# A change to a kernel

A Trainium2 kernel in raw Bass. Each change is traced through the code before it is run; then its result is given, and at the end why.

## The inputs

From the reference program:

~~~python
kernel_name = 'mk_conv_attn_hybrid_d2_conv_nchw256_r2_53d833'
~~~

The reference program's inputs, by name, type and shape:

~~~text
x: float32 [4, 128, 32, 32]
L0_conv_theta_w: float32 [64, 128]
L0_conv_phi_w: float32 [64, 128]
L0_conv_proj_w: float32 [128, 128]
L1_attn_Wk: float32 [128, 128]
L1_attn_bk: float32 [128]
L1_attn_Wq: float32 [128, 128]
L1_attn_bq: float32 [128]
L1_attn_Wv: float32 [128, 128]
L1_attn_bv: float32 [128]
L1_ffn_Wg: float32 [128, 8]
L1_ffn_bg: float32 [8]
L1_ffn_W1: float32 [8, 128, 512]
L1_ffn_b1: float32 [8, 512]
L1_ffn_W2: float32 [8, 512, 128]
L1_ffn_b2: float32 [8, 128]
~~~

## The kernel

This version passes the check below. Parts that the changes do not touch are left out, as marked.

~~~python
import math
from contextlib import ExitStack
import concourse.bass as bass
from concourse import mybir
F32 = mybir.dt.float32
F16 = mybir.dt.float16
BF16 = mybir.dt.bfloat16
I32 = mybir.dt.int32
U32 = mybir.dt.uint32
ALU = mybir.AluOpType
ACT = mybir.ActivationFunctionType
AX = mybir.AxisListType
# ... lines 13 to 15 left out
T = S // P
TT = B * T
PAIRS = T // 2
# ... lines 19 to 32 left out
CAP = TT * P + TR
CT = CAP // TR
MT = TT * P // TR
FIRST = 8
SECOND = 8
REST = TT * P * 2 // TR + E - FIRST - SECOND
NT = TT * P * 2 // TR + E - 1
# ... lines 40 to 44 left out
def build(nc, x, theta_w, phi_w, proj_w, Wk, bk, Wq, bq, Wv, bv, Wg, bg, W1, b1, W2, b2, out):
    ds = bass.ds
    with ExitStack() as ctx:
# ... lines 48 to 56 left out
        TOK = sb("TOK", [P, TT, P], F32)
        ZZ = sb("ZZ", [P, TT, ROW], F16)
# ... lines 59 to 116 left out
        WT = sb("WT", [P, 2, TT], F32)
# ... lines 118 to 160 left out
        ybuf = nc.dram_tensor("ybuf", [2 * TT * P + PADS * TR, P], F32, kind="Internal").ap()
# ... lines 162 to 207 left out
        z_split = sem("z_split")
# ... lines 209 to 311 left out
        def _(sp):
# ... lines 313 to 355 left out
            def pads():
                sp.wait_ge(pad_ready, 1)
                for e in range(E):
                    r = sp.value_load(padrow[0:1, e:e + 1], min_val=e * CAP, max_val=e * CAP + TT * P)
# ... lines 360 to 409 left out
        def _(pool):
# ... lines 411 to 417 left out
            iot(ZN[:, :, 0], [[2 * P, TT]], base=0, channel_multiplier=2).then_inc(iotas, 1)
            nc.gpsimd.memset(padid[:, :, :, 1], 2 * E).then_inc(iotas, 1)
            iot(padid[:, :, :, 0], [[TR, PADS], [P, 2]], base=2 * TT * P - 1, channel_multiplier=1) \
# ... lines 421 to 444 left out
            pool.wait_ge(pick_zero, 1)
            for r in (0, 32):
                k = slice(r, r + E)
                nc.gpsimd.tensor_copy(pick[k], ident32[k, k].unsqueeze(2).to_broadcast([E, E, P])) \
                    .then_inc(picks_made, 1)
                pool.wait_ge(picks_made, r // 32 + 1)
            def scatter(t):
                for q in range(2):
                    nc.gpsimd.indirect_dma_start(
                        out=zbuf, out_offset=bass.IndirectOffsetOnAxis(ap=posi[:, q, t:t + 1], axis=0),
                        in_=ZZ[:, t, :], in_offset=None).then_inc(scattered[t // T], 16)
            for s in STEPS:
                u, a, _, _ = roles(s)
                before = pair_before(s)
                if s >= UNITS or (u is None and a is None and before is None):
                    continue
                def normalise(a_, i):
                    n = i + (PAIRS * a_ + 1)
                    t = ds(i * 2 + T * (a_ % B), 2)
                    k = ds(i * 2, 2)
                    def wide(r, first=0):
                        return r.unsqueeze(2).to_broadcast([P, 2, P - first])
                    pool.wait_ge(mv_ready, 2 * i + (T * a_ + 2))
                    nc.gpsimd.tensor_tensor(ZC[:], TOK[:, t, :], wide(mv[:, a_ % 2, k, 0]), ALU.subtract) \
                        .then_inc(zc_ready, 1)
                    pool.wait_ge(zc_ready, n)
                    pool.wait_ge(newton, i * 3 + (3 * PAIRS * a_ + 3))
                    nc.gpsimd.tensor_tensor(ZZ[:, t, 1:P], ZC[:, :, 1:P], wide(rstd[:, a_ % 2, k], 1), ALU.mult)
                    nc.gpsimd.tensor_tensor(Z[:, :, 1:P], ZC[:, :, 1:P], wide(rstd[:, a_ % 2, k], 1), ALU.mult).then_inc(zh_ready, 1)
                def split_last(i):
                    pool.wait_ge(z_ready, i + 1)
                    t = T * (a % B) + 2 * i
                    nc.gpsimd.tensor_tensor(ZZ[:, t:t + 2, P + 1:2 * P], (Z, ZC)[i % 2][:, :, 1:P], ZZ[:, t:t + 2, 1:P],
                                            ALU.subtract).then_inc(z_split, 1)
                def split(a_, i):
                    pool.wait_ge(zh_ready, i + (PAIRS * a_ + 1))
                    t = ds(i * 2 + T * (a_ % B), 2)
                    nc.gpsimd.tensor_tensor(ZZ[:, t, P + 1:2 * P], Z[:, :, 1:P], ZZ[:, t, 1:P], ALU.subtract) \
                        .then_inc(z_split, 1)
                def e_low(w, i):
                    pool.wait_ge(sc_free, second_half(i + PAIRS * w, 1) + 2)
                    c = slice(HALF, S)
                    nc.gpsimd.tensor_tensor(EL[:, w % 2, ds(i * 2, 2), c], E32h[1], EH[:, w % 2, ds(i * 2, 2), c],
                                            ALU.subtract).then_inc(e32_free[1], 1)
                def pair(i, before):
                    if before is not None:
                        normalise(*before)
                        split(*before)
                    late = late_pair(u, a, i)
                    if late is not None:
                        e_low(*late)
                if s < UNITS - 1:
                    def low_weights(i):
                        pool.wait_ge(wexp_scaled, i + 1)
                        c = ds(i * S, S)
                        nc.gpsimd.tensor_tensor(W1L[:, c], Xw[:, c], W1H[:, c], ALU.subtract).then_inc(wexp_lo, 1)
                    if s == 3:
                        pool.wait_ge(w1_in, 16 * (2 + E))
                        for t in W10b:
                            nc.gpsimd.memset(t[0:1, :], 0.0).then_inc(w1_zeroed, 1)
                        pool.wait_ge(w1_zeroed, 2)
                    def expert_rows(i):
                        c = slice(i * S, (i + 1) * S)
                        nc.gpsimd.tensor_tensor(Xw[:, c], Xw[:, c], W10b[i // 2][:, i % 2 * S:(i % 2 + 1) * S],
                                                ALU.subtract).then_inc(w1_augmented, 1)
                    pair(0, before)
                    if s == 3:
                        expert_rows(0)
                    if s == 5:
                        low_weights(0)
                    if s == 3:
                        for i in range(1, PAIRS):
                            pair(i, (a, i - 1))
                            expert_rows(i)
                        continue
                    with pool.Fori(1, PAIRS) as i:
                        pair(i, None if a is None else (a, i - 1))
                        if s == 5:
                            low_weights(i)
                else:
# ... lines 525 to 536 stand in the diff
            def put(j):
                b = j % Y_BUFS
                pool.wait_ge(y_ready, j + 1)
                for q in range(2):
                    nc.gpsimd.indirect_dma_start(
                        out=ybuf, out_offset=bass.IndirectOffsetOnAxis(ap=yid[:, b, q:q + 1], axis=0),
                        in_=y32[:, b, q, :], in_offset=None).then_inc(y_out[b], 16)
            for j in range(NT):
                put(j)
        @block.tensor
        def _(pe):
            def mm(o, w, r, start, stop):
                return nc.tensor.matmul(o, w, r, start=start, stop=stop)
            pe.wait_ge(const_ready, 2)
            pe.wait_ge(w_in, 16 * 3)
            nc.tensor.transpose(SC[:, 0, 0:P], W32[:, 0, :], ident32[:])
            nc.tensor.transpose(SC[:, 0, P:2 * P], W32[:, 1, :], ident32[:]).then_inc(wt_full, 1)
            for s in STEPS:
                u, a, m, v = roles(s)
                n_mx = mx_pairs(s)
                def residual_stream():
                    pe.wait_ge(x_in[v], 16)
                    pe.wait_ge(mx_free, n_mx)
                    for t in range(T):
                        last = nc.tensor.transpose(MX[:, t * P:(t + 1) * P], X[:, v, t * P:(t + 1) * P], ident32[:])
                    last.then_inc(mx_full, 1)
                lay = None if v is None else 0 if v < B else 1
                if v == B:
                    pe.wait_ge(w_ready, 3)
                def transposes(i):
                    bank, _ = product(v, "rows")
                    o_ = rows_product()
                    pe.wait_ge(pr_free[bank], used(v, "rows", i) + 1)
                    pe.wait_ge(z_split, i + (PAIRS * (v - B) + 2))
                    for h in range(2):
                        for q in range(2):
                            t = i * 2 + (T * (v % B) + q)
                            at = h * 256 + q * P
                            last = mm(o_[:, at:at + P], ZZ[:, ds(t, 1), h * P:(h + 1) * P], ident16[:], True, True)
                    last.then_inc(pr_full[bank], 1)
                def stream():
                    return (KH[:, v % 3], KL[:, v % 3]) if lay else (X16h, X16l)
                def values(i):
                    bank, o = product(v, "values")
                    pe.wait_ge(pr_free[bank], used(v, "values", i) + 1)
                    if lay:
                        pe.wait_ge(pr_free[0], used(v, "rows", i) + 2)
                    xh, xl = stream()
                    for q in range(2):
                        c = i * 256 + q * P
                        o_ = o[:, q * P:(q + 1) * P]
                        mm(o_, xh[:, ds(c, P)], W16[:, lay, 2, 0, :], True, False)
                        mm(o_, xh[:, ds(c, P)], W16[:, lay, 2, 1, :], False, False)
                        last = mm(o_, xl[:, ds(c, P)], W16[:, lay, 2, 0, :], False, True)
                    last.then_inc(pr_full[bank], 1)
                def projected(name, i):
                    bank, o_ = product(v, name)
                    j = 0 if name == "queries" else 1
                    pe.wait_ge(pr_free[bank], used(v, name, i) + 1)
                    xh, xl = stream()
                    mm(o_, W16[:, lay, j, 0, :], xh[:, ds(i * 256, 256)], True, False)
                    mm(o_, W16[:, lay, j, 0, :], xl[:, ds(i * 256, 256)], False, False)
                    last = mm(o_, W16[:, lay, j, 1, :], xh[:, ds(i * 256, 256)], False, True)
                    last.then_inc(pr_full[bank], 1)
                def maxima(i, p):
                    pe.wait_ge(mx_free, i * 2 + (n_mx + p + 1))
                    for h in range(2):
                        last = mm(MX[:, h * HALF:(h + 1) * HALF], QH[:, m % 3, ds(i * 256 + p * P, P)],
                                  KH[:, m % 3, h * HALF:(h + 1) * HALF], True, True)
                    last.then_inc(mx_full, 1)
                def scores(x, i, p, h):
                    w = x % 3
                    n = i + PAIRS * x
                    kh = KH[:, w, ds(i * 256 + p * P, P)]
                    kl = KL[:, w, ds(i * 256 + p * P, P)]
                    if h == 0:
                        pe.wait_ge(sc_free, p + 1 if x == 0 and isinstance(i, int) and i == 0 else first_half(n, p))
                    else:
                        pe.wait_ge(sc_free, second_half(n, p))
                    c = slice(h * HALF, (h + 1) * HALF)
# ... lines 617 to 656 left out
                def rows_whole():
                    for h in range(2):
# ... lines 659 to 661 left out
                        for t in range(h * PAIRS, (h + 1) * PAIRS):
                            if t % 2 == 0:
                                pe.wait_ge(z_split, t // 2 + (PAIRS * (v - B) + 2))
# ... lines 665 to 684 left out
                def pair(i, first, second=False, rest=False):
# ... lines 686 to 732 left out
                if s == UNITS - 1:
                    for i in range(PAIRS):
                        pair(i, i == 0, i == 1, i >= 2)
                    continue
                pair(0, True)
                if s == UNITS:
                    rows_whole()
                    rank(1)
                    pair(1, False, second=True)
                    logits_whole()
                    pair(2, False, rest=True)
                    rank(2)
                    pair(3, False, rest=True)
# ... lines 746 to 750 left out
                pair(1, False, second=True)
# ... lines 752 to 754 left out
                with pe.Fori(2, PAIRS) as i:
                    pair(i, False, rest=True)
# ... lines 757 to 853 left out
        def _(act):
# ... lines 855 to 874 left out
            for s in STEPS:
# ... lines 876 to 931 left out
                def pair(i, before, first=False):
                    late = late_pair(u, a, i)
                    if u is not None:
                        exponentials(u, i, 0, 0)
                    if first and v is not None and v < B:
                        residual_stream()
                        high_x()
                    if v is not None and v >= B:
                        transposed(i)
                    if u is not None:
                        exponentials(u, i, 1, 0)
                    if before is not None:
                        rstds(*before)
                    if late is not None:
                        exponentials(*late, 0, 1)
                    if v is not None and v < UNITS:
                        values(i)
                    if late is not None:
                        exponentials(*late, 1, 1)
                    if v is not None and v < UNITS:
                        projected("queries", i)
                    if v is not None and v < B:
                        projected("keys", i)
                    if s == 4:
                        first_weights(i)
# ... lines 957 to 960 left out
                def normalise(a_, i):
                    n = PAIRS * (a_ - UNITS + 2) + i
                    act.wait_ge(shifted, n + 1)
                    act.wait_ge(z_split, PAIRS * a_ + i + (1 if n == 0 else 0))
# ... lines 965 to 981 left out
                if s == UNITS - 1:
                    pair(0, before, True)
                    for i in range(1, PAIRS):
                        pair(i, (a, i - 1))
# ... lines 986 to 1011 left out
                pair(0, before, True)
                if s == 0:
                    later_weights()
                    pair(1, None)
                    gram_high()
                with act.Fori(2 if s == 0 else 1, PAIRS) as i:
                    pair(i, None if a is None else (a, i - 1))
# ... lines 1019 to 1046 left out
        def _(dve):
# ... lines 1048 to 1068 left out
            nc.vector.memset(rstd[:], 0.0).then_inc(z_split, 1)
# ... lines 1070 to 1194 left out
            for s in STEPS:
# ... lines 1196 to 1238 left out
                    dve.wait_ge(pv_free, i * 2 + (T * a + p + 3))
                def counted(i, p):
                    dve.wait_ge(stats_ready, i * 2 + (T * a + p + 1))
                def e_low(i):
                    g = i + PAIRS * u
                    dve.wait_ge(sc_free, (2 if g == 0 else first_half(g, 1)) + 2)
                    c = slice(0, HALF)
                    nc.vector.tensor_tensor(EL[:, u % 2, ds(i * 2, 2), c], E32h[0], EH[:, u % 2, ds(i * 2, 2), c],
                                            ALU.subtract).then_inc(e32_free[0], 1)
                def e_low_late(w, i):
                    dve.wait_ge(sc_free, second_half(i + PAIRS * w, 1) + 2)
                    c = slice(HALF, S)
                    nc.vector.tensor_tensor(EL[:, w % 2, 2 * i:2 * i + 2, c], E32h[1],
                                            EH[:, w % 2, 2 * i:2 * i + 2, c], ALU.subtract).then_inc(e32_free[1], 1)
                def sums(i, p):
                    k = i * 2 + (T * a + p)
                    dve.wait_ge(pv_full, k + 1)
                    nc.vector.reciprocal(rec[:], PV[:, p, P:VW]).then_inc(rec_ready, 1)
                def residual(i, p):
                    k = i * 2 + (T * a + p)
                    t = ds(i * 2 + (T * (a % B) + p), 1)
                    dve.wait_ge(rec_ready, k + 1)
                    nc.vector.scalar_tensor_tensor(out=TOK[:, t, :], in0=PV[:, p, 0:P], scalar=rec[:, 0:1],
                                                   in1=TOK[:, t, :], op0=ALU.mult, op1=ALU.add).then_inc(pv_free, 1)
                def statistics(i, p):
                    nc.vector.bn_stats(stats[:, p, :], TOK[:, ds(i * 2 + (T * (a % B) + p), 1), :]) \
                        .then_inc(stats_ready, 1)
                def moments(i, p):
                    nc.vector.bn_aggr(mv[:, a % 2, i * 2 + p, :], stats[:, p, :]).then_inc(mv_ready, 1)
                def newton_square(a_, i):
                    dve.wait_ge(r0_ready, i + (PAIRS * a_ + 1))
                    nc.vector.tensor_tensor(nt[:], r0[:], r0[:], ALU.mult).then_inc(newton, 1)
                def newton_slope(a_, i):
                    dve.wait_ge(newton, i * 3 + (3 * PAIRS * a_ + 1))
                    nc.vector.scalar_tensor_tensor(out=nt2[:], in0=mv[:, a_ % 2, 2 * i:2 * i + 2, 1], scalar=EPS,
                                                   in1=nt[:], op0=ALU.add, op1=ALU.mult).then_inc(newton, 1)
                def newton_end(a_, i):
                    dve.wait_ge(newton, i * 3 + (3 * PAIRS * a_ + 2))
                    nc.vector.scalar_tensor_tensor(out=rstd[:, a_ % 2, 2 * i:2 * i + 2], in0=nt2[:],
                                                   scalar=3 * RK * RK, in1=r0[:], op0=ALU.subtract, op1=ALU.mult,
                                                   reverse0=True).then_inc(newton, 1)
                def shift(a_, i):
                    dve.wait_ge(newton, i * 3 + (3 * PAIRS * a_ + 3))
                    k = slice(2 * i, 2 * i + 2)
                    nc.vector.scalar_tensor_tensor(out=nmr[:, a_ % 2, k], in0=mv[:, a_ % 2, k, 0], scalar=-1.0,
                                                   in1=rstd[:, a_ % 2, k], op0=ALU.mult, op1=ALU.mult) \
                        .then_inc(shifted, 1)
                def split(a_, i):
                    n = PAIRS * (a_ - UNITS + 2) + i
                    dve.wait_ge(z_ready, n + 1)
                    t = T * (a_ % B) + 2 * i
                    nc.vector.tensor_tensor(ZZ[:, t:t + 2, P + 1:2 * P], (Z, ZC)[n % 2][:, :, 1:P], ZZ[:, t:t + 2, 1:P],
                                            ALU.subtract).then_inc(z_split, 1)
                def logits_whole():
                    bank, product_ = product(v, "logits", T * E)
                    dve.wait_ge(pr_full[bank], uses_before(v, bank) + 1)
                    nc.vector.tensor_scalar(LG[:, v % 2], product_.rearrange("p (t e) -> p t e", e=E), 1 / WS, None,
                                            ALU.mult).then_inc(pr_free[bank], 1)
                    dve.wait_ge(pr_free[bank], uses_before(v, bank) + 2)
                def second_weights(i):
                    dve.wait_ge(wexp_scaled, PAIRS + i + 1)
                    g = slice(i * T, (i + 1) * T)
                    nc.vector.scalar_tensor_tensor(out=W2HL[:, g, 1, :], in0=Xg[:, g, :], scalar=WS,
                                                   in1=W2HL[:, g, 0, :], op0=ALU.mult, op1=ALU.subtract) \
                        .then_inc(wexp_lo, 1)
                on_a, on_m, on_u, on_v = (r is not None for r in (a, m, u, v))
                first_before = pair_before(s)
                def pair(i, before):
                    if on_m:
                        maxima(i, 0)
                    if on_u:
                        e_low(i)
                    if before is not None:
                        newton_square(*before)
                        newton_slope(*before)
                    if on_a:
                        sums(i, 0)
                    if before is not None:
                        newton_end(*before)
                    if on_a:
# ... lines 1319 to 1324 stand in the diff
                        maxima(i, 1)
                    if on_a:
                        written(i, 0)
                    if on_v and v < UNITS:
                        values(i)
                    if on_a:
                        statistics(i, 0)
                    if on_m and i % 2 == 1:
                        scaled(i // 2)
                    if on_v and v < UNITS:
                        queries(i)
                    if on_a:
                        counted(i, 0)
                        moments(i, 0)
                        sums(i, 1)
                    if on_v and v < B:
                        keys(i)
                    if on_v and v >= UNITS:
                        logits(i)
                    if on_a:
                        residual(i, 1)
                        written(i, 1)
                        statistics(i, 1)
                        counted(i, 1)
                        moments(i, 1)
                def last_unit_pair(i):
                    sums(i, 0)
                    if i > 0:
                        newton_square(a, i - 1)
                    residual(i, 0)
                    if i > 0:
                        newton_slope(a, i - 1)
                    written(i, 0)
                    if i > 0:
                        newton_end(a, i - 1)
                    statistics(i, 0)
                    if i > 0:
                        shift(a, i - 1)
                    counted(i, 0)
                    moments(i, 0)
                    sums(i, 1)
                    residual(i, 1)
                    written(i, 1)
                    statistics(i, 1)
                    counted(i, 1)
                    moments(i, 1)
                    if i > 0:
                        split(a, i - 1)
                if s == UNITS:
# ... lines 1374 to 1379 stand in the diff
                    last_unit_pair(0)
                    place(1)
                    weigh(1)
                    last_unit_pair(1)
                    counted_tiles(takes[:], ALU.is_ge, TR)
                    full_tiles(0, FIRST)
                    logits_whole()
                    tops(2)
                    picks(2)
                    last_unit_pair(2)
                    place(2)
                    weigh(2)
                    last_unit_pair(3)
                    continue
                if s == UNITS + 1:
                    for part in (newton_square, newton_slope, newton_end, shift):
                        part(*first_before)
                    counted_tiles(touched[:], ALU.is_gt, 0)
                    second_weights(0)
                    split(*first_before)
                    for i in range(1, PAIRS):
                        second_weights(i)
                    logits_whole()
                    continue
                pair(0, first_before)
                for i in range(1, PAIRS):
                    pair(i, (a, i - 1) if on_a else None)
                    if s == 0 and i == 2:
                        later_weights()
                    if s == UNITS - 1 and i == 1:
                        weigh(0)
                if s == UNITS - 2:
                    tops(0)
                    picks(0)
                if s == -1:
                    augment()
            def low_halves(j):
                b = j % 2
                dve.wait_ge(hh_ready, j + 1)
                if j >= 2:
                    dve.wait_ge(y_full, j - 1)
                nc.vector.tensor_tensor(hl[:, b, :], h32[:, b, :], hh[:, b, :], ALU.subtract).then_inc(hl_ready, 1)
            def output(j):
                b = j % Y_BUFS
                if j >= Y_BUFS:
                    dve.wait_ge(y_out[b], 32 * (j // Y_BUFS))
                words = tin[:, j % IN_BUFS, :, 2 * P:ROW].bitcast(I32)
                nc.vector.scalar_tensor_tensor(out=yid[:, b, :], in0=words[:, :, 1], scalar=tabf[:, 1, j:j + 1],
                                               in1=words[:, :, 0], op0=ALU.not_equal, op1=ALU.add)
                dve.wait_ge(y_full, j + 1)
                sums = MX[:, (j % 2) * HALF:(j % 2 + 1) * HALF].rearrange("p (q k d) -> p q d k", q=2, k=2)
                nc.vector.reduce_sum(y32[:, b], sums, AX.X).then_inc(y_ready, 1)
            def mix(n):
                t, half = divmod(n, 2)
                if half == 0:
                    if t < (B - 1) * T and t % PAIRS == 0:
                        dve.wait_ge(y_in[t // PAIRS], 16)
                    if t >= (B - 1) * T and t % 2 == 0:
                        dve.wait_ge(y_in[2 * (B - 1) + t % T // 2], 16)
                    src, w = yin[t // T][:, t % T, 0, :], WT[:, 0, t:t + 1]
                else:
                    src, w = yin[t // T][:, t % T, 1, :], WT[:, 1, t:t + 1]
                    dve.wait_ge(mixed, t + 1)
                nc.vector.scalar_tensor_tensor(out=TOK[:, t, :], in0=src, scalar=w, in1=TOK[:, t, :], op0=ALU.mult,
                                               op1=ALU.add).then_inc(summed if half else mixed, 1)
            def mixes(ns):
                tiles_ = sorted(set(n // 2 for n in ns))
                for half in range(2):
                    for t in tiles_:
                        mix(2 * t + half)
            tops(B - 1)
            picks(B - 1)
            for j in range(NT):
                low_halves(j)
                if j >= 2:
                    output(j - 2)
                if j == 0:
                    counted_tiles(takes[:], ALU.is_ge, TR)
                if j == 1:
                    place(B - 1)
# ... lines 1460 to 1491 left out
~~~

## The check

Each version is built for the chip and then run in the instruction-level simulator with its race detector on. The run must end, and the outputs must be finite and agree with the reference within bounds. A version can fail by a data race, a semaphore race, a deadlock, NaN or inf, wrong values, a read of memory that it has not written, or a refusal by the build. The simulator fills memory that was never written with NaN and refuses most reads of bytes that still belong to an earlier tile.

## Change 1, to the kernel above

~~~diff
--- before.py
+++ after.py
@@ -525,12 +525,11 @@
                     pair(0, before)
                     for i in range(1, PAIRS):
                         split_last(i - 1)
-                        pair(i, None)
                         if i == 1:
                             pool.wait_ge(rows_ready, 1)
-                        scatter(2 * i - 2)
-                        scatter(2 * i - 1)
-            for t in range(2 * PAIRS - 2, TT):
+                        for t in range(3 * i - 3, min(3 * i, T)):
+                            scatter(t)
+            for t in range(T, TT):
                 if t % T == 0:
                     pool.wait_ge(rows_ready, t // T + 1)
                 scatter(t)
@@ -1319,6 +1318,7 @@
                         residual(i, 0)
                     if u == UNITS - 1 and i > 0:
                         shift(*before)
+                        e_low_late(u, i - 1)
                     if u == UNITS - 1 and i == 0:
                         place(0)
                     if on_m:
@@ -1374,6 +1374,7 @@
                     for part in (newton_square, newton_slope, newton_end, shift):
                         part(*first_before)
                     tops(1)
+                    dve.wait_ge(z_split, PAIRS * (a - 1) + PAIRS)
                     split(*first_before)
                     picks(1)
                     e_low_late(a, PAIRS - 1)
~~~

### Trace

1. Hunks, in order.
   - Pool, last-unit branch: `pair(i, None)` goes. `scatter` takes three tiles a trip (`range(3*i-3, min(3*i, T))`), and the tail starts at `T`. It touches `ZZ`, `posi`, `zbuf`, `scattered`, `rows_ready`, and through `e_low` also `EL`, `E32h[1]`, `e32_free[1]`.
   - DVE `pair`, when `u == UNITS - 1 and i > 0`: adds `e_low_late(u, i - 1)`.
   - DVE at `s == UNITS`: adds a wait on `z_split` before `split(*first_before)`.

2. Constants. PE writes out pairs 0 to 3 at `s == UNITS`, so PAIRS=4 and T=8. `tops(0)`, `tops(1)`, `tops(2)`, `tops(B-1)` indicate B=4 and UNITS=8. The printed uses fit a=s-1 and v=s+2, with m absent at s=7; `roles` itself is left out.

3. Scatter coverage. Trip 1 issues tiles 0,1,2; trip 2 issues 3,4,5; trip 3 has `range(6, 8)`, so 6,7. The tail covers 8 to 31. Each tile goes once. Tile 8 meets `t % T == 0` and waits `rows_ready` 2. All eight early tiles belong to batch 0, which needs `rows_ready` 1, and that wait precedes tile 0. `scattered[t // T]` still receives 16 increments of 16 per batch.

4. Are `ZZ` tiles 2 to 7 final that early? Batch 0 was last normalised as unit 4. PE transposes for v=8 wait on `z_split` for unit 4 before logits exist, and `rows_ready` 1 follows from those logits through `place(0)`. At s=7 the splits write pair 3 of unit 5 and pairs 0 to 2 of unit 6, tiles 14 to 21, disjoint from 0 to 7. The body of `place` is left out, but the tail's own rule `rows_ready, t // T + 1` treats the count as covering a batch.

5. Who now computes the late `EL`? Pool `pair(0, before)` stays and handles the late half of (6,3). DVE trips 1, 2, 3 handle (7,0), (7,1), (7,2); the existing `e_low_late(a, PAIRS - 1)` at s=8 handles (7,3). With pool trips 1 to 3 formerly taking (u, i-1), each half is computed once. `late_pair` is left out, but this is the mapping that existing call continues. Wait value, slot w%2, column range and increment equal those of pool `e_low`.

6. Could pool's increment of `e32_free[1]` for (6,3) and DVE's for (7,0) land in either order? DVE waits `sc_free >= second_half(28, 1) + 2`, met by ScalarE exponentials that write `E32h[1]` for (7,0). ScalarE can overwrite `E32h[1]` only after pool has read (6,3), which is what `e32_free[1]` signals. The ScalarE wait is among left-out lines; the passing version already hands this semaphore from pool to DVE at s=8 by that chain. Pool, ScalarE, DVE are then ordered.

7. Can the new DVE wait block its own producer? In trip 1 DVE stops after `shift(6,0)`. ScalarE `pair(1)` must pass `rstds(6,0)`, needing moments from trip 0, and any `normalise`, needing `shifted`, which has just been issued. Its early exponentials precede the late ones, and `e32_free[0]` was advanced by `e_low(i)` at the head of the DVE trip. PE needs `pv_free`: residual (i,0) and the previous trip's (i-1,1) are done. What follows the new call includes `sums(i,1)`, `residual(i,1)` and `logits(i)`, needed by later PE products. PE's inner order is left out; no printed line makes scores (7,i-1) need them. `maxima(i, 1)` is absent at s=7. Trips 2 and 3 repeat this.

8. Does pool block? `split_last(0)` needs `z_ready` 1, from `shift(6,0)` in DVE trip 1, after `place(0)` in trip 0. The earlier `rows_ready` wait is therefore no new hold. ScalarE `normalise(6,2)` needs `z_split` 24+2=26, reached by `split_last(0)`; (6,3) needs 27, reached by `split_last(1)`.

9. `z_split` count: 1 from the `rstd` memset, 24 for units 0 to 5, 3 from `split_last`, giving 28. The added wait at s=8 is 4*(7-1)+4 = 28, exactly the value after `split_last(2)`. Is it needed? `z_ready` for (6,3) only implies 27, so pool's third increment could otherwise race DVE's fourth once pool's `e_low` chain is gone. The wait closes that. Its source needs `shift(6,2)`, issued in s=7 trip 3, so no cycle arises.

10. Operands: DVE reads `E32h[1]` and `EH` and writes `EL`, the same form as the existing s=8 call; `i` is a Python integer there. `EL[7 % 2]` last served unit 5, whose products finished before s=7: DVE waited `pv_full` for it during s=6.

11. Weighing: no fault found. The riskiest new access is DVE's write of `EL` and read of `E32h[1]` in trips 1 to 3, closed by `dve.wait_ge(sc_free, second_half(i + PAIRS * w, 1) + 2)`; the handoff of `z_split` is closed by the added wait for 28. The remaining doubt is a cycle through PE's unprinted order. Forecast: it passes.

Verdict before the run: it passes the check (chance of passing: 84 in 100).

### Result

The version passed the check. It also gave the right result on a Trainium2 chip.

## Why change 1 passed

A near version failed with a semaphore race:

~~~text
SemaphoreRace: DVE (I-13061) increments semaphore 151:z_split from 28 to 29 and is not ordered after PE (I-6289)'s wait for it >= 28, which can be met by Pool (I-1783) (incremented it to 28) and also by this update: on hardware the wait may pass after either.
~~~

From that version to this one:

~~~diff
--- before.py
+++ after.py
@@ -1375,4 +1375,5 @@
                         part(*first_before)
                     tops(1)
+                    dve.wait_ge(z_split, PAIRS * (a - 1) + PAIRS)
                     split(*first_before)
                     picks(1)
~~~

The fragile place is `z_split` where unit 6's last splits change engine. Pool's `split_last(2)` brings it to 1 + 24 + 3 = 28, and DVE's `split(*first_before)` at `s == UNITS` to 29. PE waits in `rows_whole` with `t // 2 + (PAIRS * (v - B) + 2)`, which gives 28 for v = 10, t = 4.

DVE's `z_ready` wait implies only that ScalarE passed its `z_split` wait for 27. Without another edge, DVE could increment while pool's third is pending, so a count of 28 would not say which split had finished. The near version lacks only the new wait. Its message names this: DVE's 28 to 29 is not ordered after PE's wait for 28, which Pool's increment or DVE's can meet.

The line `dve.wait_ge(z_split, PAIRS * (a - 1) + PAIRS)` waits for 4 * 6 + 4 = 28, so PE's threshold is already met when DVE adds one. The rule comes from the message.

In the starting kernel the likely protection was pool's `pair(3, None)` after `split_last(2)`: its late `e_low` increments `e32_free[1]`, on which ScalarE's later exponentials, ahead of its last `normalise`, depend. Those ScalarE waits are left out. The change removed that call. `shift(6,2)`, issued by DVE in `s == UNITS - 1`, feeds the third split, so the wait closes no cycle.

The trace in hindsight. Step 9 decided it: it counted 28, saw that `z_ready` implies only 27, tied the need to the removed pool `e_low` chain, and ruled out a cycle. It framed the danger as two increments racing and did not name PE's wait for 28, the victim in the near version's message.



Steps 2, 5, 6 and 7 leaned on left-out lines: `roles`, `late_pair`, ScalarE's wait on `e32_free[1]`, and PE's inner order. Step 4 leaned on the unseen body of `place`. The pass settles the doubts about a cycle through PE and about the early scatters in the simulator, and the stated chip result was also right.

To carry over. When work moved off an engine carried the only signal after its last increment of a shared semaphore, recount what the next incrementing engine has waited for. Where its increment could stand in for an earlier one at another engine's wait for that count, it must be ordered after the earlier increments, by having seen the full count or through another chain of waits, or after that wait; otherwise that wait can be met by the wrong increment.
